# A change to a kernel

A Trainium2 kernel in raw Bass. Each change is traced through the code before it is run; then its result is given, and at the end why.

## The inputs

From the reference program:

~~~python
kernel_name = 'mk_adaln_d2_jaxref_r8_339e1a'
~~~

The reference program's inputs, by name, type and shape:

~~~text
L0_attn_x: float32 [2, 1024, 128]
L0_attn_W_in: float32 [512, 128]
L0_attn_conv_w: float32 [256, 4]
L0_attn_conv_b: float32 [256]
L0_attn_W_x: float32 [96, 256]
L0_attn_W_dt: float32 [256, 64]
L0_attn_b_dt: float32 [256]
L0_attn_A_log: float32 [256, 16]
L0_attn_D_param: float32 [256]
L0_attn_W_out: float32 [128, 256]
L0_ffn_router_w: float32 [8, 128]
L0_ffn_w1: float32 [8, 512, 128]
L0_ffn_b1: float32 [8, 512]
L0_ffn_w2: float32 [8, 128, 512]
L0_ffn_b2: float32 [8, 128]
L0_c: float32 [2, 128]
L0_wmod: float32 [128, 768]
L1_attn_rms_weight: float32 [128]
L1_attn_w_A: float32 [128, 128]
L1_attn_b_A: float32 [128]
L1_attn_w_x: float32 [128, 128]
L1_attn_w_sidegate: float32 [128, 128]
L1_attn_w_output: float32 [128, 128]
L1_attn_w_o: float32 [128, 128]
L1_ffn_router_w: float32 [16, 128]
L1_ffn_router_bias: float32 [16]
L1_ffn_bank_mag: float32 [16, 128, 256]
L1_ffn_bank_freq: float32 [16, 128, 256]
L1_ffn_bank_phase: float32 [16, 256]
L1_ffn_bank_down: float32 [16, 256, 128]
L1_ffn_norm_w: float32 [128]
L1_c: float32 [2, 128]
L1_wmod: float32 [128, 768]
~~~

## The kernel

This version passes the check below. Parts that the changes do not touch are left out, as marked.

~~~python
from contextlib import ExitStack
import concourse.bass as bass
from concourse import mybir
F32 = mybir.dt.float32
BF16 = mybir.dt.bfloat16
I32 = mybir.dt.int32
ALU = mybir.AluOpType
ACT = mybir.ActivationFunctionType
AX = mybir.AxisListType.X
P = 128
BATCH = 2
T = 2048
NTILE = T // P
CHUNK = 512
NCHUNK = T // CHUNK
CT = CHUNK // P
SEQ = T // BATCH
C = 128
DIN = 256
ND = DIN // P
# ... lines 21 to 53 left out
SA, CA, GA, SB, CB, GB = range(6)
TP, C_BANK, Y_BANK = 0, 0, 6
DECAY = ((0, 1), (2, 5))
FRONT, BACK = 3, 4
# ... lines 58 to 79 left out
K, NCONST = columns([("ident", P), ("tri", P), ("sel", NS), ("eiota", E1), ("jiota", ST1),
                     ("reset", E1 * NTILE)])
def adaln_two_layers(nc, x, consts, vecs, w_in, conv_rows, w_x, w_dt, w_out, w1, b1, w2, b2, wmod,
                     w4, wo, mf, phase, down, norm_w, rbias1, out):
# ... lines 84 to 91 left out
    with ctx:
# ... lines 93 to 110 left out
        h_tok = put("h_tok", [P, NTILE, C])
# ... lines 112 to 158 left out
        hR = put("hR", [P, CHUNK])
        nw_s = put("nw_s", [P, C])
        rb1_s = put("rb1_s", [P, E1])
# ... lines 162 to 166 left out
        b2_s, s_at = place("b2_s", [P, E0, C], at=e)
# ... lines 168 to 192 left out
        xcT, e = place("xcT", [P, 2, ND, CHUNK], at=e)
        zsT, e = place("zsT", [P, 2, ND, CHUNK], at=e)
        dtT, e = place("dtT", [P, 2, ND, CHUNK], at=e)
        uT, e = place("uT", [P, 2, ND, CHUNK], at=e)
# ... lines 197 to 210 left out
        b1_r, e1 = place("b1_r", [E0 * FK0, P], at=e1)
# ... lines 212 to 257 left out
        ps = ctx.enter_context(nc.psum_tensor("ps", [P, 8, CHUNK], F32))
        def bank(b, n=1):
            return ps[:, b, :] if n == 1 else ps[:, b:b + n, :]
# ... lines 261 to 263 left out
        def decay_of(g, d):
            return bank(DECAY[g % 2][d])
# ... lines 266 to 271 left out
            c, n = divmod(g, NS)
            return c * NS + (1 if n == 0 else n + 1 if n >= NS - 3 else n if n % 2 == 0 else n + 2)
        def conv_bank(c, d):
            return FRONT if c else (FRONT, 5)[d]
        def dbl_bank(c):
            return FRONT if c else 7
        def dt_bank(d):
            return (FRONT, BACK)[d]
        def out_bank(c):
            return BACK if c + 1 < NCHUNK else FRONT
        def z_bank(c, d):
# ... lines 283 to 291 stand in the diff
 "modT_ps prep_done y_scaled ln1 rs1 rms1 rs2 xhat1 t1_ps sq1 ss_ps xn1 o1_ps x1_added ln2 xhat2 t2_ps hT2 rows1 p4_ps p4_a p4_side p4_gate gated_y b_gated carried in_f1 "
 "xt_ps1 xt_sb1 freq_ps1 mag_ps1 up_abs1 mag_sb1 up_sb1 soft_e1 soft_l1 theta1 whole1 turned1 trig1 hid1 dn_ps1 dn_sb1 "
 "o_mix o_sq o_rstd o_final stored slots_ready back_ps spread padded counts_ready act_chain dve_chain pool_chain phase_ready bank_scaled w_scaled").split()
        S = {n: sem(n) for n in names}
        loaded = [sem(f"rows_loaded{u}") for u in range(XR)]
        gathered = [sem(f"gathered{c}") for c in range(NCHUNK)]
        b_loaded = [sem(f"b_loaded{u}") for u in range(BRING)]
        c_loaded = [sem(f"c_loaded{u}") for u in range(CRING)]
        saved = [sem(f"rows_out{u}") for u in range(XR)]
        w1_loaded = [sem(f"w1_loaded{u}") for u in range(WR)]
        mf_loaded = w1_loaded + [sem("mf_loaded")]
# ... lines 303 to 321 left out
        @block.sync
        def _(sp):
            sp.dma_start(vec[:, :], vecs).then_inc(S["in_small"], 16)
            sp.dma_start(cst[:, :], consts).then_inc(S["in_small"], 16)
            for c in range(NCHUNK):
                sp.dma_start(x_tok[:, c * CT:(c + 1) * CT, :], x_rows[:, c * CT:(c + 1) * CT, :]).then_inc(S["in_x"], 16)
            sp.dma_start(wmod_s[:, :, :], wmod).then_inc(S["in_wmod"], 16)
            for dst, src in ((win_s[:, :], w_in), (convr_s[:, :, :], conv_rows.partition_broadcast(P)),
                             (wx_s[:, :, :], w_x), (wdt_s[:, :], w_dt), (wout_s[:, :, :], w_out)):
                sp.dma_start(dst, src).then_inc(S["in_ssm"], 16)
            later = []
# ... lines 333 to 340 stand in the diff
            def save_rows(c):
                sp.wait_ge(S["h_ready"], NCHUNK + c + 1)
                rows = h_dram[1 + c * CHUNK:1 + (c + 1) * CHUNK, :].rearrange("(t p) c -> p t c", p=P)
                sp.dma_start(rows, h_tok[:, c * CT:(c + 1) * CT, :]).then_inc(S["h_saved"], 16)
            sp.wait_ge(S["zeros_set"], 1)
            sp.dma_start(h_dram[0:1, :], zero_s[0:1, :]).then_inc(S["h_saved"], 16)
            for c in range(NCHUNK):
                sp.wait_ge(S["bcf_ready"], c + 1)
                sp.dma_start(b_rows[c], bc_f[:, c % 2, :]).then_inc(S["b_rows_saved"], 16)
                sp.wait_ge(S["b_rows_saved"], 16 * (c + 1))
                for k in range(c * NS // 2, (c + 1) * NS // 2):
                    n = 2 * k - c * NS
                    if k >= BRING:
                        sp.wait_ge(S["bu_ready"], 2 * (k - BRING + 1))
                    sp.dma_start(b_sb[:, k % BRING, :, :], b_rows[c, n:n + 2, :].partition_broadcast(P)).then_inc(b_loaded[k % BRING], 16)
                    if k >= CRING:
                        sp.wait_ge(S["prod_pool"], k - CRING + 1)
                        sp.wait_ge(S["prod_ready"], k - CRING + 1)
# ... lines 359 to 365 stand in the diff
            sp.wait_ge(S["x_added"], NCHUNK)
            sp.dma_start(w4_s[:, :, :], w4).then_inc(S["in_l1"], 16)
            sp.dma_start(wo_s[:, :], wo).then_inc(S["in_l1"], 16)
            sp.wait_ge(S["tiles_ready"], 1)
            expert = experts(sp, 0)
            for j in range(ST0):
                e = expert(j)
                if j >= WR:
                    sp.wait_ge(S["up_ps0"], j - WR + 1)
                sp.dma_start(w1r[:, j % WR, :], w1[:, bass.ds(e, 1), :].rearrange("p a f -> p (a f)")).then_inc(w1_loaded[j % WR], 16)
                if WR <= j < WR + 2 * E1:
# ... lines 377 to 379 left out
                    else:
                        sp.dma_start(down_s[:, es, :, :], down[:, es, :, :]).then_inc(S["in_down"], 16)
# ... lines 382 to 435 left out
        def _(pool):
            chain = [0]
            def then(ins):
                chain[0] += 1
                ins.then_inc(S["pool_chain"], 1)
                pool.wait_ge(S["pool_chain"], chain[0])
# ... lines 442 to 468 left out
            pool.wait_ge(S["mod_ps"], 2 * BATCH)
            pool.memset(zero_s[:, :], 0.0).then_inc(S["zeros_set"], 1)
            pool.memset(hT[:, :, 0:PAD], 0.0).then_inc(S["pad_zeroed"], 1)
            pool.memset(ones_c[:, :], 1.0 / C).then_inc(S["pad_zeroed"], 1)
            def inputs(g):
                c, n = divmod(g, NS)
                if n == 0:
                    pool.wait_ge(S["dt_ready"], 2 * c + 2)
                k = g // 2
                pool.wait_ge(b_loaded[k % BRING], 16 * (k // BRING + 1))
                if g >= RING:
                    pool.wait_ge(S["scan_done"], 2 * (g - RING + 1))
                nc.gpsimd.tensor_tensor(bu[:, g % RING, :, :], uT[:, c % 2, :, :],
                                        b_sb[:, k % BRING, g % 2, :].unsqueeze(1).broadcast_to([P, ND, CHUNK]),
                                        ALU.mult).then_inc(S["bu_ready"], 1)
            def products(g):
                k = g // 2
                pool.wait_ge(c_loaded[k % CRING], 16 * (k // CRING + 1))
                pool.wait_ge(S["scan_done"], 2 * g + 2)
                if g >= RING:
                    pool.wait_ge(S["sum_done"], summed(g - RING))
                nc.gpsimd.tensor_tensor(prod[:, g % RING, :, :], hs[:, k % HRING, :, :],
                                        c_sb[:, k % CRING, 1, :].unsqueeze(1).broadcast_to([P, ND, CHUNK]),
                                        ALU.mult).then_inc(S["prod_pool"], 1)
            def router_rows(c):
                h = h_tok[:, c * CT:(c + 1) * CT, :]
                wide = lambda k: mod[:, 0, c // 2, k, :].unsqueeze(1).broadcast_to([P, CT, C])
                pool.wait_ge(S["hT_ps"], NCHUNK + c + 1)
                then(nc.gpsimd.tensor_tensor(h, h, wide(CB), ALU.mult))
                nc.gpsimd.tensor_tensor(h, h, wide(SB), ALU.add).then_inc(S["h_ready"], 1)
# ... lines 499 to 504 left out
            router_rows(NCHUNK - 1)
            pool.wait_ge(S["rows_ready"], 1)
            pool.wait_ge(S["h_saved"], 16 * (NCHUNK + 1))
# ... lines 508 to 513 left out
            def inverse_std(c, moments_done, done):
# ... lines 515 to 526 left out
            inverse_std(0, "ln1", "rs1")
            weigh_first(2)
            inverse_std(1, "ln1", "rs1")
            weigh_first(3)
            inverse_std(2, "ln1", "rs1")
            inverse_std(3, "ln1", "rs1")
            def spread_rows(c, k):
                pool.wait_ge(S["slots_ready"], c + 1)
                pool.wait_ge(S["rows1"], c + 1)
                for t in range(c * CT, (c + 1) * CT):
                    pool.indirect_dma_start(x_slots, bass.IndirectOffsetOnAxis(ap=slot_i[:, k, t:t + 1], axis=0),
                                            h_tok[:, t, :], None).then_inc(S["spread"], 16)
            inverse_std(0, "ln2", "rs2")
            inverse_std(1, "ln2", "rs2")
            inverse_std(2, "ln2", "rs2")
            spread_rows(0, 0)
            inverse_std(3, "ln2", "rs2")
# ... lines 544 to 551 left out
        def _(act):
            chain = [0]
            def then(ins):
                chain[0] += 1
                ins.then_inc(S["act_chain"], 1)
                act.wait_ge(S["act_chain"], chain[0])
# ... lines 558 to 567 left out
            act.wait_ge(S["in_small"], 32)
            act.wait_ge(S["consts_b"], 6)
            nc.scalar.activation(sc_wide[:, :, :], vec[:, V["c"]].unsqueeze(2).broadcast_to([P, 2 * BATCH, P]), ACT.Silu).then_inc(S["mod_silu"], 1)
# ... lines 571 to 574 left out
            def columns_first(c):
                act.wait_ge(S["hT_ps"], c + 1)
                act.wait_ge(S["pad_zeroed"], 1)
                nc.scalar.activation(chunk_of(hT, c), bank(TP), ACT.Copy).then_inc(S["hT_sb"], 1)
            def z_copy(c, d):
                if c >= 2:
                    act.wait_ge(S["y_ready"], c - 1)
                act.wait_ge(S["z_ps"], 2 * c + d + 1)
                nc.scalar.activation(zsT[:, c % 2, d, :], bank(z_bank(c, d)), ACT.Copy).then_inc(S["z_raw"], 1)
            def conv_copy(c, d):
                act.wait_ge(S["conv_ps"], 2 * c + d + 1)
                nc.scalar.activation(xcT[:, c % 2, d, :], bank(conv_bank(c, d)), ACT.Identity,
                                     bias=conv_b[:, d:d + 1]).then_inc(S["xc_raw"], 1)
            def silus(c):
                act.preload_act_table_set(SILU_TANH_SIN)
                if c < NCHUNK:
                    act.wait_ge(S["xc_raw"], 2 * c + 2)
                    nc.scalar.activation(xcT[:, c % 2, :, :], xcT[:, c % 2, :, :], ACT.Silu).then_inc(S["xc_ready"], 1)
                if c:
                    act.wait_ge(S["z_raw"], 2 * c)
                    nc.scalar.activation(zsT[:, (c - 1) % 2, :, :], zsT[:, (c - 1) % 2, :, :], ACT.Silu).then_inc(S["zs_ready"], 1)
                act.preload_act_table_set(LOG_EXP)
            def low_and_rows(c):
                b = dbl_bank(c)
                act.wait_ge(S["dbl_ps"], c + 1)
                if c >= 2:
                    act.wait_ge(S["b_rows_saved"], 16 * (c - 1))
                nc.scalar.activation(dtlow[:, :], ps[0:R, b, :], ACT.Copy).then_inc(S["dtlow_sb"], 1)
                nc.scalar.activation(bc_f[:, c % 2, :], ps[R:R + 2 * NS, b, :], ACT.Copy).then_inc(S["bcf_ready"], 1)
            def dt_parts(c, d):
                b = dt_bank(d)
                act.wait_ge(S["dt_ps"], 2 * c + d + 1)
                if c >= 2:
                    act.wait_ge(S["o_ps"], c - 1)
                if c:
                    act.wait_ge(S["dt_ready"], 2 * c)
                nc.scalar.activation(dtT[:, c % 2, d, :], bank(b), ACT.Relu, bias=b_dt[:, d:d + 1])
                nc.scalar.activation(softp[:, d, :], bank(b), ACT.Abs, bias=b_dt[:, d:d + 1]).then_inc(S["dt_taken"], 1)
            def dt_logs(c, d):
# ... lines 614 to 623 stand in the diff
                        act.wait_ge(S["carried"], carries(g - 1))
                    elif g >= 2:
                        act.wait_ge(S["scan_done"], 2 * g + d - 3)
                    nc.scalar.activation(decay_of(g, d), dtT[:, c % 2, d, :], ACT.Exp,
                                         scale=neg_a[:, d, n:n + 1]).then_inc(S["a_ready"], 1)
            def carry_out(g):
                c, n = divmod(g, NS)
                if g % 2:
                    act.wait_ge(S["scan_done"], 2 * g + 2)
                    last = hs[:, g // 2 % HRING, :, CHUNK - 1:CHUNK]
                else:
                    act.wait_ge(S["prod_ready"], g // 2 + 1)
                    last = even_states()[:, :, CHUNK - 1:CHUNK]
                nc.scalar.activation(carry[:, :, n:n + 1], last, ACT.Copy).then_inc(S["carried"], 1)
            def normed_rows(c):
                act.wait_ge(S["rs1"], c + 1)
                for t in range(CT):
                    ins = nc.scalar.activation(h_tok[:, c * CT + t, :], x_tok[:, c * CT + t, :], ACT.Identity,
                                               bias=ln_nmr[:, c, t:t + 1], scale=ln_rs[:, c, t:t + 1])
                ins.then_inc(S["xhat1"], 1)
            def columns_out(c):
# ... lines 645 to 654 stand in the diff
            conv_copy(0, 1)
            silus(0)
            columns_first(1)
            low_and_rows(0)
            columns_first(2)
            dt_parts(0, 0)
            dt_logs(0, 0)
            dt_parts(0, 1)
            dt_logs(0, 1)
            columns_first(3)
            act.wait_ge(S["modT_ps"], 1)
# ... lines 666 to 671 stand in the diff
                if c % 2 == 0 and g % 2:
                    carry_out(g - 1)
                if g + 1 < STEPS:
                    decays(g + 1)
                if c % 2 == 0 and g % 2:
                    carry_out(g)
                if g == 1:
                    z_copy(0, 0)
                    z_copy(0, 1)
                if n in before and c + 1 < NCHUNK:
# ... lines 682 to 692 stand in the diff
            nc.scalar.activation(phaseT[:, :, :], ps[:, C_BANK, PHASE_AT:PHASE_AT + FK1 * E1].rearrange("p (e k) -> p e k", k=FK1), ACT.Identity,
                                 bias=eps_s[:, 2:3], scale=1.0 / (2 * PI)).then_inc(S["phase_ready"], 1)
            nc.scalar.activation(b1T[:, :, :], ps[:, C_BANK, 0:FK0 * E0].rearrange("p (e k) -> p e k", k=FK0), ACT.Copy).then_inc(S["b1_ready"], 1)
            after[12](NCHUNK - 1)
            after[14](NCHUNK - 1)
            act.wait_ge(S["pick_exp"], 1)
            nc.scalar.activation(route[:, 8, 0:E0 * NTILE], route[:, 8, 0:E0 * NTILE], ACT.Exp).then_inc(S["pick_exp_done"], 1)
            for k in range(2):
                act.wait_ge(S["j_hot_ready"], k + 1)
                nc.scalar.activation(j_rows[:, k, ST0:2 * ST0, :], j_hot[:, k, 0:ST0, :], ACT.Copy,
                                     scale=p_next[:, 0:1]).then_inc(S["lo_ready"], 1)
            def copy_xt0(j):
                act.wait_ge(S["xt_ps0"], j + 3)
                nc.scalar.activation(xt0[:, j % 2, :], ps[:, j % 2, 0:P], ACT.Copy).then_inc(S["xt_sb0"], 1)
# ... lines 707 to 723 left out
            nc.scalar.activation(mf_s[:, :, H1:2 * H1], mf_s[:, :, H1:2 * H1], ACT.Copy, scale=1.0 / (2 * PI)).then_inc(S["bank_scaled"], 1)
            act.preload_act_table_set(LOG_EXP)
            def normed(c, rs_done, counted, done):
                act.wait_ge(S[rs_done], counted + c + 1)
                for t in range(CT):
                    ins = nc.scalar.activation(h_tok[:, c * CT + t, :], x_tok[:, c * CT + t, :], ACT.Identity,
                                               bias=ln_nmr[:, c, t:t + 1], scale=ln_rs[:, c, t:t + 1])
                ins.then_inc(S[done], 1)
            def columns_in(c):
# ... lines 733 to 735 left out
                nc.scalar.activation(chunk_of(hT, c), bank(XT1), ACT.Identity, bias=modT[:, b, 1:2], scale=modT[:, b, 0:1])
                if c:
                    act.wait_ge(S["ss_ps"], c)
                nc.scalar.activation(sq1[:, :], bank(XT1), ACT.Square, bias=modT[:, b, 1:2], scale=modT[:, b, 0:1]).then_inc(S["sq1"], 1)
            def rms_columns(c):
                act.wait_ge(S["ss_ps"], c + 1)
                then(nc.scalar.activation(xnT[:, c, :], bank(SQ1), ACT.Ln, bias=eps_s[:, 0:1]))
                nc.scalar.activation(xnT[:, c, :], xnT[:, c, :], ACT.Exp, scale=-0.5).then_inc(S["rms1"], 1)
            def columns_router(c):
                b = c // 2
                act.wait_ge(S["t2_ps"], c + 1)
                nc.scalar.activation(chunk_of(hT, c), bank(XT2), ACT.Identity, bias=modT[:, b, 3:4], scale=modT[:, b, 2:3]).then_inc(S["hT2"], 1)
            def sigmoids(c):
                cs = slice(c * CHUNK, (c + 1) * CHUNK)
                act.wait_ge(S["p4_ps"], 4 * c + 2)
                nc.scalar.activation(sideT[:, cs], bank(PS), ACT.Sigmoid).then_inc(S["p4_side"], 1)
# ... lines 752 to 754 left out
                nc.scalar.activation(aT[:, cs], bank(PA), ACT.Sigmoid, bias=vec[:, V["ba"]]).then_inc(S["p4_a"], 1)
                act.wait_ge(S["p4_ps"], 4 * c + 4)
                nc.scalar.activation(gateT[:, cs], bank(PG), ACT.Sigmoid).then_inc(S["p4_gate"], 1)
            def rows_out(c):
                act.wait_ge(S["back_ps"], c + 1)
                nc.scalar.activation(h_tok[:, c * CT:(c + 1) * CT, :].rearrange("p t c -> p (t c)"), bank((PS, PG)[c % 2]),
                                     ACT.Copy).then_inc(S["rows1"], 1)
# ... lines 762 to 796 left out
            def copy_xt1(p):
                n = len(pair(p)) * P
                act.wait_ge(S["xt_ps1"], 2 * p + len(pair(p)) + 2)
                nc.scalar.activation(xt1[:, p % 2, 0:n], ps[:, p % 2, 0:n], ACT.Copy).then_inc(S["xt_sb1"], 1)
# ... lines 801 to 808 left out
            def mag_copy(p):
# ... lines 810 to 813 left out
                nc.scalar.activation(mag[:, at:at + n, :].rearrange("p a h -> p (a h)"), ps[:, 3 + p % 2 * 2, 0:n * H1],
                                     ACT.Copy).then_inc(S["mag_sb1"], 1)
# ... lines 816 to 855 left out
            def weigh_second(c):
                act.wait_ge(gathered[c], 16 * 4)
                for t in range(c * CT, (c + 1) * CT):
                    ins = nc.scalar.activation(y1[0][:, t, :], y1[0][:, t, :], ACT.Copy, scale=wts[:, 0, t:t + 1])
# ... lines 860 to 868 left out
        def _(pe):
            def transposes(c):
                pe.wait_ge(S["h_ready"], c + 1)
                if c:
                    pe.wait_ge(S["hT_sb"], c)
                for t in range(CT):
                    last = nc.tensor.transpose(ps[:, TP, t * P:(t + 1) * P], h_tok[:, c * CT + t, :], ident)
                last.then_inc(S["hT_ps"], 1)
            def score_first(c):
                pe.wait_ge(S["hT_sb"], NCHUNK + c + 1)
                for t in range(CT):
                    last = nc.tensor.matmul(ps[:, BACK, t * E1:t * E1 + E0], hR[:, t * P:(t + 1) * P],
# ... lines 881 to 894 left out
                            pe.wait_ge(S["p_hot_ready"], 4 * l + 2 * k + t // (NTILE // 2) + 1)
                        last = nc.tensor.matmul(ps[:, b, 0:2 * st], p_hot[:, k, :, t], j_rows[:, k, 0:2 * st, t],
                                                start=k + t == 0, stop=k == 1 and t == NTILE - 1)
                last.then_inc(S["table_ps"], 1)
            pe.wait_ge(S["mod_silu"], 1)
            pe.wait_ge(S["in_wmod"], 16)
            pe.wait_ge(S["in_small"], 32)
            for lb, (q0, q1) in enumerate(((1, 2), (3, 4), (5, 6), (7, 0))):
                w = wmod_s[:, lb // BATCH, :]
                nc.tensor.matmul(bank(q0), sc_wide[:, lb, :], w[:, 0:CHUNK], start=True, stop=True)
                nc.tensor.matmul(ps[:, q1, 0:2 * C], sc_wide[:, lb, :], w[:, CHUNK:6 * C], start=True, stop=True).then_inc(S["mod_ps"], 1)
# ... lines 906 to 912 stand in the diff
                nc.tensor.matmul(bank(z_bank(c, d)), win_s[:, DIN + d * P:DIN + (d + 1) * P], hT[:, b, lo:lo + CHUNK],
                                 start=True, stop=True).then_inc(S["z_ps"], 1)
            def conv(c, d):
                pe.wait_ge(S["hT_sb"], c + 1)
                pe.wait_ge(S["w_scaled"], 1)
                if c:
                    pe.wait_ge(S["z_raw"], 2 * c) if d == 0 else pe.wait_ge(S["xc_raw"], 2 * c + 1)
                b, lo = c // 2, c % 2 * CHUNK
                for k in range(TAPS):
                    last = nc.tensor.matmul(bank(conv_bank(c, d)), wconv[:, k, d * P:(d + 1) * P], hT[:, b, lo + k:lo + k + CHUNK],
                                            start=k == 0, stop=k == TAPS - 1)
# ... lines 924 to 929 stand in the diff
            def dt_rows(c, d):
                if d == 0:
                    pe.wait_ge(S["dtlow_sb"], c + 1)
                    pe.wait_ge(S["bcf_ready"], c + 1)
                elif c >= 2:
                    pe.wait_ge(S["x_added"], c - 1)
                elif c == 1:
                    pe.wait_ge(S["z_raw"], 2)
                nc.tensor.matmul(bank(dt_bank(d)), wdt_s[:, d * P:(d + 1) * P], dtlow[:, :], start=True, stop=True).then_inc(S["dt_ps"], 1)
            def add_up(g):
                n = g % NS
                for d in range(ND):
                    last = nc.tensor.matmul(bank(Y_BANK + d), ident, prod[:, g % RING, d, :], start=n == 0, stop=n == NS - 1)
                last.then_inc(S["sum_done"], 1)
            def skip(c, d):
# ... lines 945 to 951 stand in the diff
                for t in range(CT):
                    for d in range(ND):
                        last = nc.tensor.matmul(ps[:, out_bank(c), t * P:(t + 1) * P], yT[:, d, t * P:(t + 1) * P],
                                                wout_g[:, c // 2, d, :], start=d == 0, stop=d == ND - 1)
                last.then_inc(S["o_ps"], 1)
# ... lines 957 to 968 stand in the diff
            transposes(0)
            pe.wait_ge(S["in_ssm"], 80)
            conv(0, 0)
            conv(0, 1)
            transposes(1)
            low_rows(0)
            transposes(2)
            dt_rows(0, 0)
            dt_rows(0, 1)
            transposes(3)
            z_half(0, 0)
            z_half(0, 1)
            for b in range(BATCH):
                for i, k in enumerate((CB, SB)):
                    last = nc.tensor.matmul(ps[:, Y_BANK, b * 2 + i:b * 2 + i + 1], mod[:, 0, b, k, :], ident[:, 0:1], start=True, stop=True)
            last.then_inc(S["modT_ps"], 1)
            pe.wait_ge(S["hT_sb"], NCHUNK)
            for k in range(PAIRS):
                c, m = divmod(k, NS // 2)
                if m in before and c + 1 < NCHUNK:
                    before[m](c + 1)
                if m == 4 and c + 1 < NCHUNK:
# ... lines 991 to 996 stand in the diff
                pe.wait_ge(S["prod_ready"], k + 1)
                if m == 0 and c:
                    pe.wait_ge(S["y_ready"], c)
                add_up(2 * k)
                if 0 < m < NS // 2 - 1:
                    pe.wait_ge(S["prod_pool"], k)
                    add_up(2 * k - 1)
                if m in (5, 6):
                    skip(c, m - 5)
                if m == NS // 2 - 1:
                    pe.wait_ge(S["prod_pool"], k + 1)
# ... lines 1008 to 1013 stand in the diff
            for b in range(BATCH):
                for i, k in enumerate((CA, SA, CB, SB)):
                    at = MOD_AT + b * 4 + i
                    last = nc.tensor.matmul(ps[:, C_BANK, at:at + 1], mod[:, 1, b, k, :], ident[:, 0:1], start=True, stop=True)
            last = nc.tensor.transpose(ps[:, C_BANK, PHASE_AT:PHASE_AT + FK1 * E1], phase_r[:, :], ident[0:FK1 * E1, 0:FK1 * E1])
            last.then_inc(S["modT_ps"], 1)
            rows_back(NCHUNK - 1)
            score_first(NCHUNK - 1)
            ranks(E0)
            table(0, ST0)
            def turn_x(j):
                pe.wait_ge(loaded[j % XR], 16 * (j // XR + 1))
                nc.tensor.transpose(ps[:, j % 2, 0:P], xl0[:, j % (2 * XR), :], ident).then_inc(S["xt_ps0"], 1)
# ... lines 1027 to 1047 left out
            pe.wait_ge(S["in_w1"], 16 * (E0 + 1))
# ... lines 1049 to 1060 left out
            def rows_in(c):
# ... lines 1062 to 1064 left out
                for t in range(CT):
                    last = nc.tensor.transpose(ps[:, XT1, t * P:(t + 1) * P], h_tok[:, c * CT + t, :], ident)
                last.then_inc(S["t1_ps"], 1)
            def mean_square(c):
# ... lines 1069 to 1071 left out
                nc.tensor.matmul(bank(SQ1), ones_c[:, :], sq1[:, :], start=True, stop=True).then_inc(S["ss_ps"], 1)
            def project_in(c, first=0, end=4):
                pe.wait_ge(S["xn1"], c + 1)
                for m, b, free in ((1, PX, "b_gated"), (2, PS, "p4_side"), (0, PA, "p4_a"), (3, PG, "p4_gate"))[first:end]:
                    if c:
                        pe.wait_ge(S[free], c)
                    nc.tensor.matmul(bank(b), w4_s[:, m, :], xnT[:, c, :], start=True, stop=True).then_inc(S["p4_ps"], 1)
# ... lines 1079 to 1089 left out
            def rows_router(c):
# ... lines 1091 to 1093 left out
                for t in range(CT):
                    last = nc.tensor.transpose(ps[:, XT2, t * P:(t + 1) * P], h_tok[:, c * CT + t, :], ident)
# ... lines 1096 to 1105 left out
            def rows_modulated(c):
# ... lines 1107 to 1111 left out
                for t in range(CT):
                    last = nc.tensor.transpose(ps[:, (PS, PG)[c % 2], t * P:(t + 1) * P], h[:, t * P:(t + 1) * P], ident)
# ... lines 1114 to 1165 left out
            def turn_pair(p):
                done, base = slots_loaded(p)
                pe.wait_ge(done, base + 16 * len(pair(p)))
                for j in pair(p):
                    nc.tensor.transpose(ps[:, p % 2, j % 2 * P:(j % 2 + 1) * P], xl1[:, j % (2 * XR), :], ident).then_inc(S["xt_ps1"], 1)
# ... lines 1171 to 1197 left out
            pe.wait_ge(S["in_down"], 16 * E1)
# ... lines 1199 to 1212 left out
        def _(dve):
            chain = [0]
            def then(ins):
                chain[0] += 1
                ins.then_inc(S["dve_chain"], 1)
                dve.wait_ge(S["dve_chain"], chain[0])
# ... lines 1219 to 1231 left out
            def modulate(c, scale, shift):
                h = h_tok[:, c * CT:(c + 1) * CT, :]
                wide = lambda k: mod[:, 0, c // 2, k, :].unsqueeze(1).broadcast_to([P, CT, C])
                then(nc.vector.tensor_tensor(h, h, wide(scale), ALU.mult))
                nc.vector.tensor_tensor(h, h, wide(shift), ALU.add).then_inc(S["h_ready"], 1)
            def norm_scale(c):
                dve.wait_ge(S["ln_rstd"], c + 1)
                for t in range(CT):
                    ins = nc.vector.tensor_scalar(h_tok[:, c * CT + t, :], x_tok[:, c * CT + t, :], ln_mean[:, c, t:t + 1],
                                                  ln_rs[:, c, t:t + 1], ALU.subtract, ALU.mult)
                then(ins)
                modulate(c, CA, SA)
            def inverse_std(c):
# ... lines 1245 to 1253 stand in the diff
                then(ins)
                for t in range(CT):
                    ins = nc.vector.bn_aggr(ln_mv[:, c, t, :], stats[:, t, :])
                ins.then_inc(S[done], 1)
            def take_logits(c):
                dve.wait_ge(S["logit_ps"], c + 1)
                src = ps[:, BACK, 0:CT * E1].rearrange("p (t e) -> p t e", e=E1)[:, :, 0:E0]
                dst = route[:, 0, 0:E0 * NTILE].rearrange("p (e t) -> p t e", t=NTILE)[:, c * CT:(c + 1) * CT, :]
                nc.vector.tensor_copy(dst, src).then_inc(S["logit_sb"], 1)
                dve.wait_ge(S["logit_sb"], c + 1)
            def best_second(c):
# ... lines 1265 to 1273 left out
                nc.vector.tensor_tensor(te(0), ps[:, SCORE[c % 2], 0:CT * E1].rearrange("p (t e) -> p t e", e=E1), over_t(rb1_s[:, :]),
# ... lines 1275 to 1423 left out
            dve.wait_ge(S["in_small"], 32)
            then(nc.vector.tensor_scalar(tri_b[:, :], cst[:, K["tri"]], -1.0, 1.0, ALU.mult, ALU.add))
            for d in range(ND):
                nc.vector.tensor_scalar(diag_d[:, d, :], ident, d_skip[:, d:d + 1], None, ALU.mult)
            dve.wait_ge(S["neg_ready"], 1)
            nc.vector.tensor_scalar(neg_a[:, :, :], neg_a[:, :, :], -1.0, None, ALU.mult).then_inc(S["neg_ready"], 1)
            for c in range(NCHUNK):
                dve.wait_ge(S["in_x"], 16 * NCHUNK)
                norm_stats(c)
            for lb, (q0, q1) in enumerate(((1, 2), (3, 4), (5, 6), (7, 0))):
                dve.wait_ge(S["mod_ps"], lb + 1)
                m = mod[:, lb // BATCH, lb % BATCH, :, :].rearrange("p k c -> p (k c)")
                nc.vector.tensor_copy(m[:, 0:CHUNK], bank(q0))
                ins = nc.vector.tensor_copy(m[:, CHUNK:6 * C], ps[:, q1, 0:2 * C])
            ins.then_inc(S["mod_done"], 1)
            dve.wait_ge(S["mod_done"], 1)
            every = mod[:, :, :, :, :].rearrange("p l b k c -> p (l b) k c")
            for k in (CA, CB):
                then(nc.vector.tensor_scalar(every[:, :, k, :], every[:, :, k, :], 1.0, None, ALU.add))
            norm_scale(0)
            dve.wait_ge(S["in_ssm"], 80)
# ... lines 1445 to 1449 left out
                g = every[:, :, k, :]
                s0 = prod[:, 0, 0, :].rearrange("p (a c) -> p a c", a=4)
                s1 = prod[:, 0, 1, :].rearrange("p (a c) -> p a c", a=4)
                nc.vector.tensor_scalar(s0, g, 0.0, 2.0, ALU.is_ge, ALU.mult)
                then(nc.vector.scalar_tensor_tensor(out=s1, in0=g, scalar=-1.0, in1=g, op0=ALU.mult, op1=ALU.max))
                nc.vector.tensor_scalar(s0, s0, 1.0, None, ALU.subtract)
                then(nc.vector.tensor_scalar(s1, s1, 0.25, None, ALU.max))
                then(nc.vector.tensor_tensor(g, s0, s1, ALU.mult))
            for b in range(BATCH):
                then(nc.vector.tensor_tensor(wout_g[:, b, :, :], wout_s[:, :, :],
                                             mod[:, 0, b, GA, :].unsqueeze(1).broadcast_to([P, ND, C]), ALU.mult))
# ... lines 1461 to 1468 stand in the diff
                    dve.wait_ge(S["bu_ready"], g + 1)
                    if g >= RING and g % 2:
                        dve.wait_ge(S["carried"], carries(g - RING + 1))
                        dve.wait_ge(S["prod_pool"], (g - RING) // 2 + 1)
                    if c % 2:
                        dve.wait_ge(S["carried"], carries(g))
                dve.wait_ge(S["a_ready"], 2 * g + d + 1)
                out = hs[:, g // 2 % HRING, d, :] if g % 2 else decay_of(g, d)
                nc.vector.tensor_tensor_scan(out, decay_of(g, d), bu[:, g % RING, d, :], carry[:, d, n:n + 1] if c % 2 else 0.0,
                                             ALU.mult, ALU.add).then_inc(S["scan_done"], 1)
            def products(g):
                k = g // 2
                dve.wait_ge(c_loaded[k % CRING], 16 * (k // CRING + 1))
                dve.wait_ge(S["scan_done"], 2 * g + 2)
                if g >= RING:
                    dve.wait_ge(S["sum_done"], summed(g - RING))
                nc.vector.tensor_tensor(prod[:, g % RING, :, :], even_states(),
                                        c_sb[:, k % CRING, 0, :].unsqueeze(1).broadcast_to([P, ND, CHUNK]),
                                        ALU.mult).then_inc(S["prod_ready"], 1)
            def gate_y(c):
                dve.wait_ge(S["sum_done"], (c + 1) * NS)
                dve.wait_ge(S["zs_ready"], c + 1)
                if c:
                    dve.wait_ge(S["o_ps"], c)
                nc.vector.tensor_tensor(yT[:, :, :], bank(Y_BANK, 2), zsT[:, c % 2, :, :], ALU.mult).then_inc(S["y_ready"], 1)
            def add_x(c):
                dve.wait_ge(S["o_ps"], c + 1)
                xs = x_tok[:, c * CT:(c + 1) * CT, :]
                nc.vector.tensor_tensor(xs, xs, bank(out_bank(c)).rearrange("p (t c) -> p t c", c=C), ALU.add).then_inc(S["x_added"], 1)
# ... lines 1498 to 1504 stand in the diff
            then(nc.vector.tensor_reduce(p_next[:, :], cst[:, K["tri"]], axis=AX, op=ALU.add))
            then(nc.vector.tensor_scalar(p_next[:, :], p_next[:, :], -1.0, float(P), ALU.mult, ALU.add))
            then(nc.vector.tensor_scalar(spare[:, :], cst[:, K["jiota"]], float(P), float(2 * T), ALU.mult, ALU.add))
            then(nc.vector.tensor_scalar(spare[:, :], spare[:, :], p_next[:, 0:1], None, ALU.add))
            for g in range(STEPS):
                c, n = divmod(g, NS)
                scan(g, 0)
                scan(g, 1)
                if g % 2 == 0:
                    products(g)
                if n == 1 and c >= 2:
# ... lines 1516 to 1518 left out
                if n in after and c:
                    after[n](c - 1)
            gate_y(NCHUNK - 1)
            take_logits(NCHUNK - 2)
            scales(ST0)
            add_x(NCHUNK - 1)
            inverse_std(NCHUNK - 1)
# ... lines 1526 to 1532 left out
            dve.wait_ge(S["in_w1"], 16 * (E0 + 1))
            dve.wait_ge(S["b1_ready"], 1)
            dve.sem_inc(S["dn_sb0"], 2)
            def second_half(j):
                e = expert(j)
                dve.wait_ge(S["up_ps0"], j + 1)
                for k in range(FK0 // 2, FK0):
                    ins = nc.vector.tensor_scalar(ht0[:, j % 2, k * P:(k + 1) * P], ps[:, 4 + j % 2, k % 2 * P:(k % 2 + 1) * P],
                                                  b1T[:, bass.ds(e, 1), k], 0.0, ALU.add, ALU.max)
                ins.then_inc(S["second_sb0"], 1)
            def bias_down(j):
                e = expert(j)
                dve.wait_ge(S["dn_ps0"], j + 1)
                if j >= XR:
                    dve.wait_ge(saved[j % XR], 16 * (j // XR))
# ... lines 1548 to 1554 stand in the diff
                then(nc.vector.tensor_scalar(w4_s[:, :, :], w4_s[:, :, :], vec[:, V["rmsw"]], None, ALU.mult))
                ga = mod[:, 1, :, GA, :]
                then(nc.vector.tensor_tensor(wo_g[:, :, :], ga, wo_s[:, :].unsqueeze(1).broadcast_to([P, BATCH, C]), ALU.mult))
                nc.vector.tensor_tensor(diag_g[:, :, :], ga, ident.unsqueeze(1).broadcast_to([P, BATCH, P]), ALU.mult).then_inc(S["prep_done"], 1)
            dve.wait_ge(S["tiles_ready"], 1)
            expert = experts(dve, 0)
            second_half(0)
            for j in range(ST0):
                if j + 1 < ST0:
                    second_half(j + 1)
                bias_down(j)
                if j == XR // 2:
# ... lines 1567 to 1569 left out
            def mix(c, l, y, o):
                if l == 0:
                    dve.wait_ge(S["y_scaled"], c + 1)
                elif c < 2:
# ... lines 1574 to 1593 left out
            def gated_scan(c):
                cs = slice(c * CHUNK, (c + 1) * CHUNK)
                dve.wait_ge(S["p4_side"], c + 1)
                nc.vector.tensor_tensor(bT[:, cs], bank(PX), sideT[:, cs], ALU.mult).then_inc(S["b_gated"], 1)
# ... lines 1598 to 1603 left out
            def attention_in(c):
                xs = x_tok[:, c * CT:(c + 1) * CT, :]
                dve.wait_ge(S["o1_ps"], c + 1)
                nc.vector.tensor_tensor(xs, xs, bank(BK1).rearrange("p (t c) -> p t c", c=C), ALU.add).then_inc(S["x1_added"], 1)
                dve.wait_ge(S["x1_added"], c + 1)
                moments(c, "ln2")
            experts_in(0)
            experts_in(1)
            experts_in(2)
            rms_scale(0)
            experts_in(3)
            rms_scale(1)
            rms_scale(2)
            rms_scale(3)
            gated_scan(0)
            gated_scan(1)
            attention_in(0)
# ... lines 1621 to 1627 stand in the diff
            best_second(1)
            best_second(2)
            best_second(3)
            nc.vector.tensor_tensor(route[:, 8, 0:NTILE], m12[:, 1, :], m12[:, 0, :], ALU.subtract).then_inc(S["pick_exp"], 1)
            totals = ps[:, RANK1[(NCHUNK - 1) % 2], CT * E1:(CT + 1) * E1]
            then(nc.vector.tensor_copy(count_f[TAB:TAB + 1, :], totals[TAB:TAB + 1, :]))
            two = count_f[TAB:TAB + 1, :].rearrange("p (g i) -> p i g", i=2)
            nc.vector.scalar_tensor_tensor(out=count_i[TAB:TAB + 1, :], in0=two[:, 1, :], scalar=float(COUNT), in1=two[:, 0, :],
                                           op0=ALU.mult, op1=ALU.add).then_inc(S["counts_ready"], 1)
            tile_ends(E1, totals)
            tile_list(1, E1, ST1)
# ... lines 1639 to 1714 left out
            nc.vector.tensor_tensor(mod[:, 1, :, GB, :], mod[:, 1, :, GB, :], nw_s[:, :].unsqueeze(1).broadcast_to([P, BATCH, C]),
# ... lines 1716 to 1732 left out
def kernel(**inputs):
# ... lines 1734 to 1748 left out
    consts[:, K["ident"]] = part == col
# ... lines 1750 to 1754 left out
    arrays = {
# ... lines 1756 to 1764 left out
        "b1": w["L0_ffn_b1"],
        "w2": w["L0_ffn_w2"].reshape(E0, C, FK0, P).transpose(3, 0, 2, 1),
        "b2": w["L0_ffn_b2"],
# ... lines 1768 to 1773 left out
        "norm_w": w["L1_ffn_norm_w"],
        "rbias1": w["L1_ffn_router_bias"],
# ... lines 1776 to 1786 left out
~~~

## The check

Each version is built for the chip and then run in the instruction-level simulator with its race detector on. The run must end, and the outputs must be finite and agree with the reference within bounds. A version can fail by a data race, a semaphore race, a deadlock, NaN or inf, wrong values, a read of memory that it has not written, or a refusal by the build. The simulator fills memory that was never written with NaN and refuses most reads of bytes that still belong to an earlier tile.

## Change 1, to the kernel above

~~~diff
--- before.py
+++ after.py
@@ -283,9 +283,9 @@
             return FRONT if c else (FRONT, BACK)[d]
         ident = cst[:, K["ident"]]
         conv_b, b_dt, d_skip = vec[:, V["convb"]], vec[:, V["bdt"]], vec[:, V["dskip"]]
-        names = ("in_small in_x in_wmod in_ssm in_w1 in_b1 in_l1 in_nw in_down zeros_set h_saved mod_silu mod_ps mod_done "
+        names = ("in_small in_x in_wmod in_ssm in_w1 in_b1 in_l1 in_down zeros_set h_saved mod_silu mod_ps mod_done "
  "consts_b ln_stats ln_rstd h_ready hT_ps hT_sb conv_ps z_ps xc_ready zs_ready dbl_ps dtlow_sb "
- "dt_ps dt_taken softp_done dt_ready bcf_ready b_rows_saved z_raw xc_raw a_ready bu_ready scan_done prod_ready prod_pool "
+ "dt_ps dt_taken softp_done dt_ready dt_copied rows_ps0 bcf_ready b_rows_saved z_raw xc_raw a_ready bu_ready scan_done prod_ready prod_pool "
  "sum_done y_ready o_ps x_added logit_ps logit_sb neg_ready pad_zeroed "
  "mask_ready rank_ps pick_exp pick_exp_done tiles_ready j_hot_ready p_hot_ready hi_ready lo_ready table_ps rows_ready "
  "xt_ps0 xt_sb0 up_ps0 first_sb0 second_sb0 dn_ps0 dn_sb0 b1_ready "
@@ -333,8 +333,8 @@
             for e in range(E0):
                 es = slice(e, e + 1)
                 later += [(w2_s[:, es, :, :], w2[:, es, :, :], "in_w1")]
-            later += [(b2_s[:, :, :], b2.partition_broadcast(P), "in_w1"), (nw_s[:, :], norm_w.partition_broadcast(P), "in_nw"),
-                      (rb1_s[:, :], rbias1.partition_broadcast(P), "in_nw"), (b1_r[:, :], b1.rearrange("e (k p) -> (e k) p", p=P), "in_b1"),
+            later += [(b2_s[:, :, :], b2.partition_broadcast(P), "in_w1"), (nw_s[:, :], norm_w.partition_broadcast(P), "in_l1"),
+                      (rb1_s[:, :], rbias1.partition_broadcast(P), "in_l1"), (b1_r[:, :], b1.rearrange("e (k p) -> (e k) p", p=P), "in_b1"),
                       (phase_r[:, :], phase.rearrange("e (k p) -> (e k) p", p=P), "in_b1")]
             sp.sem_inc(S["xt_ps0"], 2)
             sp.sem_inc(S["xt_ps1"], 2)
@@ -359,7 +359,7 @@
                     sp.dma_start(c_sb[:, k % CRING, :, :], b_rows[c, NS + n:NS + n + 2, :].partition_broadcast(P)).then_inc(c_loaded[k % CRING], 16)
                     for dst, src, done in later[k - 4:k - 3] if k >= 4 else ():
                         sp.dma_start(dst, src).then_inc(S[done], 16)
-                    if n == 4 and c >= 2:
+                    if n == 14 and c >= 2:
                         save_rows(c - 2)
             save_rows(NCHUNK - 2)
             save_rows(NCHUNK - 1)
@@ -614,10 +614,13 @@
                 act.wait_ge(S["dt_taken"], 2 * c + d + 1)
                 then(nc.scalar.activation(softp[:, d, :], softp[:, d, :], ACT.Exp, scale=-1.0))
                 nc.scalar.activation(bank(dt_bank(d)), softp[:, d, :], ACT.Ln, bias=1.0).then_inc(S["softp_done"], 1)
+            def dt_copy(c, d):
+                act.wait_ge(S["dt_ready"], 2 * c + d + 1)
+                nc.scalar.activation(dtT[:, c % 2, d, :], bank(dt_bank(d)), ACT.Copy).then_inc(S["dt_copied"], 1)
             def decays(g):
                 c, n = divmod(g, NS)
                 if n == 0:
-                    act.wait_ge(S["dt_ready"], 2 * c + 2)
+                    act.wait_ge(S["dt_copied"], 2 * c + 2)
                 for d in range(ND):
                     if g % 2 == 0 and g >= 2:
                         act.wait_ge(S["prod_ready"], g // 2)
@@ -645,10 +648,15 @@
                 act.wait_ge(S["hT_ps"], NCHUNK + c + 1)
                 if c:
                     act.wait_ge(S["logit_ps"], c)
+                    act.wait_ge(S["rows_ps0"], c)
                 b = c // 2
                 nc.scalar.activation(hR[:, :], bank(BACK), ACT.Identity, bias=modT0[:, b, 1:2], scale=modT0[:, b, 0:1]).then_inc(S["hT_sb"], 1)
+            def router_rows(c):
+                act.wait_ge(S["rows_ps0"], c + 1)
+                nc.scalar.activation(h_tok[:, c * CT:(c + 1) * CT, :].rearrange("p t c -> p (t c)"), bank(FRONT), ACT.Copy).then_inc(S["h_ready"], 1)
             before = {2: lambda c: conv_copy(c, 0), 4: lambda c: conv_copy(c, 1), 7: low_and_rows, 9: lambda c: dt_parts(c, 0),
-                      11: lambda c: dt_logs(c, 1), 13: lambda c: z_copy(c, 0), 15: lambda c: z_copy(c, 1)}
+                      11: lambda c: dt_logs(c, 1), 12: lambda c: dt_copy(c, 0), 13: lambda c: dt_copy(c, 1), 14: lambda c: z_copy(c, 0),
+                      15: lambda c: z_copy(c, 1)}
             after = {8: lambda c: rstd(1, c), 12: normed_rows, 14: columns_out}
             columns_first(0)
             conv_copy(0, 0)
@@ -666,6 +674,8 @@
             nc.scalar.activation(modT0[:, :, :], ps[:, Y_BANK, 0:BATCH * 2].rearrange("p (b k) -> p b k", k=2), ACT.Copy)
             act.wait_ge(S["neg_ready"], 2)
             act.wait_ge(S["hT_sb"], NCHUNK)
+            dt_copy(0, 0)
+            dt_copy(0, 1)
             decays(0)
             for g in range(STEPS):
                 c, n = divmod(g, NS)
@@ -682,11 +692,14 @@
                     before[n](c + 1)
                 if n == 5:
                     silus(c + 1)
+                if n == 6 and c >= 2:
+                    router_rows(c - 2)
                 if n == 10 and c + 1 < NCHUNK:
                     dt_logs(c + 1, 0)
                     dt_parts(c + 1, 1)
                 if n in after and c:
                     after[n](c - 1)
+            router_rows(NCHUNK - 2)
             after[8](NCHUNK - 1)
             act.wait_ge(S["modT_ps"], 2)
             nc.scalar.activation(modT[:, :, :], ps[:, C_BANK, MOD_AT:MOD_AT + BATCH * 4].rearrange("p (b k) -> p b k", k=4), ACT.Copy)
@@ -906,7 +919,7 @@
             pe.wait_ge(S["mod_done"], 1)
             def z_half(c, d):
                 if d == 0 or c == 0:
-                    pe.wait_ge(S["dt_ready"], 2 * c + d + 1)
+                    pe.wait_ge(S["dt_copied"], 2 * c + d + 1)
                 else:
                     pe.wait_ge(S["z_raw"], 2 * c + 1)
                 b, lo = c // 2, c % 2 * CHUNK + PAD
@@ -924,6 +937,8 @@
                 last.then_inc(S["conv_ps"], 1)
             def low_rows(c):
                 pe.wait_ge(S["xc_ready"], c + 1)
+                if c + 1 == NCHUNK:
+                    pe.wait_ge(S["h_ready"], NCHUNK + 1)
                 for d in range(ND):
                     last = nc.tensor.matmul(ps[0:R + 2 * NS, dbl_bank(c), :], wx_s[:, d, :], xcT[:, c % 2, d, :], start=d == 0, stop=d == ND - 1)
                 last.then_inc(S["dbl_ps"], 1)
@@ -945,7 +960,9 @@
                 nc.tensor.matmul(bank(Y_BANK + d), diag_d[:, d, :], xcT[:, c % 2, d, :], start=False, stop=False)
             def project_out(c):
                 if c + 1 < NCHUNK:
-                    pe.wait_ge(S["dt_ready"], 2 * c + 4)
+                    pe.wait_ge(S["dt_copied"], 2 * c + 4)
+                else:
+                    pe.wait_ge(S["h_ready"], NCHUNK + c)
                 if c and c + 1 < NCHUNK:
                     pe.wait_ge(S["logit_sb"], c)
                 pe.wait_ge(S["y_ready"], c + 1)
@@ -957,12 +974,23 @@
             def rows_back(c):
                 pe.wait_ge(S["xhat1"], c + 1)
                 if c + 2 < NCHUNK:
-                    pe.wait_ge(S["dt_ready"], 2 * c + 6)
+                    pe.wait_ge(S["dt_copied"], 2 * c + 6)
                 if c + 1 == NCHUNK:
                     pe.wait_ge(S["logit_sb"], c)
                 for t in range(CT):
                     last = nc.tensor.transpose(ps[:, BACK, t * P:(t + 1) * P], h_tok[:, c * CT + t, :], ident)
                 last.then_inc(S["hT_ps"], 1)
+            def rows_forth(c):
+                pe.wait_ge(S["hT_sb"], NCHUNK + c + 1)
+                if c == 0:
+                    pe.wait_ge(S["xc_raw"], 2 * NCHUNK)
+                elif c == 1:
+                    pe.wait_ge(S["z_raw"], 2 * NCHUNK)
+                else:
+                    pe.wait_ge(S["h_ready"], NCHUNK + c)
+                for t in range(CT):
+                    last = nc.tensor.transpose(ps[:, FRONT, t * P:(t + 1) * P], hR[:, t * P:(t + 1) * P], ident)
+                last.then_inc(S["rows_ps0"], 1)
             before = {0: lambda c: conv(c, 0), 1: lambda c: conv(c, 1), 3: low_rows, 4: lambda c: dt_rows(c, 0),
                       6: lambda c: z_half(c, 0), 7: lambda c: z_half(c, 1)}
             after = {2: project_out, 6: rows_back}
@@ -991,6 +1019,8 @@
                     dt_rows(c + 1, 1)
                 if m in after and c:
                     after[m](c - 1)
+                if m == 2 and c >= 2:
+                    rows_forth(c - 2)
                 if m == NS // 2 - 1:
                     pe.wait_ge(S["prod_pool"], k)
                     add_up(2 * k - 1)
@@ -1008,6 +1038,7 @@
                     add_up(2 * k + 1)
                 if m == NS // 2 - 1 and c:
                     score_first(c - 1)
+            rows_forth(NCHUNK - 2)
             project_out(NCHUNK - 1)
             pe.wait_ge(S["in_b1"], 32)
             nc.tensor.transpose(ps[:, C_BANK, 0:FK0 * E0], b1_r[:, :], ident[0:FK0 * E0, 0:FK0 * E0])
@@ -1245,9 +1276,6 @@
                 dve.wait_ge(S["ln_rstd"], NCHUNK + c + 1)
                 nc.vector.scalar_tensor_tensor(out=ln_nmr[:, c, :], in0=ln_mv[:, c, :, 0], scalar=-1.0, in1=ln_rs[:, c, :],
                                                op0=ALU.mult, op1=ALU.mult).then_inc(S["rs1"], 1)
-            def router_rows(c):
-                dve.wait_ge(S["hT_ps"], NCHUNK + c + 1)
-                modulate(c, CB, SB)
             def moments(c, done):
                 for t in range(CT):
                     ins = nc.vector.bn_stats(stats[:, t, :], x_tok[:, c * CT + t, :])
@@ -1461,8 +1489,8 @@
             def dt_and_u(c, d):
                 q = c % 2
                 dve.wait_ge(S["softp_done"], 2 * c + d + 1)
-                then(nc.vector.tensor_tensor(dtT[:, q, d, :], dtT[:, q, d, :], bank(dt_bank(d)), ALU.add))
-                nc.vector.tensor_tensor(uT[:, q, d, :], dtT[:, q, d, :], xcT[:, q, d, :], ALU.mult).then_inc(S["dt_ready"], 1)
+                then(nc.vector.tensor_tensor(bank(dt_bank(d)), dtT[:, q, d, :], bank(dt_bank(d)), ALU.add))
+                nc.vector.tensor_tensor(uT[:, q, d, :], bank(dt_bank(d)), xcT[:, q, d, :], ALU.mult).then_inc(S["dt_ready"], 1)
             def scan(g, d):
                 c, n = divmod(g, NS)
                 if d == 0:
@@ -1498,7 +1526,7 @@
                 dve.wait_ge(S["x_added"], c + 1)
                 moments(c, "ln_stats")
             before = {11: lambda c: dt_and_u(c, 0), 12: lambda c: dt_and_u(c, 1)}
-            after = {2: gate_y, 6: add_x, 9: inverse_std, 15: router_rows}
+            after = {2: gate_y, 6: add_x, 9: inverse_std}
             norm_scale(3)
             dt_and_u(0, 0)
             dt_and_u(0, 1)
@@ -1548,7 +1576,7 @@
                 nc.vector.tensor_tensor(ys0[:, j % XR, :], ps[:, 6 + j % 2, 0:C], b2_s[:, bass.ds(e, 1), :].rearrange("p a c -> p (a c)"),
                                         ALU.add).then_inc(S["dn_sb0"], 1)
             def attention_weights():
-                dve.wait_ge(S["in_l1"], 32)
+                dve.wait_ge(S["in_l1"], 64)
                 dve.memset(inner_f[:, :], 0.0)
                 nc.vector.tensor_copy(under_b[:, :], cst[:, K["tri"]])
                 then(nc.vector.tensor_scalar(eiota_big[:, :], cst[:, K["eiota"]], BIG, None, ALU.add))
@@ -1621,7 +1649,6 @@
             gated_scan(2)
             attention_in(1)
             gated_scan(3)
-            dve.wait_ge(S["in_nw"], 32)
             best_second(0)
             attention_in(2)
             attention_in(3)
~~~

### Trace

1. The diff, in order.
   - Names: `in_nw` goes; `dt_copied` and `rows_ps0` arrive.
   - SP: the `nw_s` and `rb1_s` loads now increment `in_l1`; `save_rows(c - 2)` moves from n == 4 to n == 14.
   - ACT: `dt_copy` (PSUM bank 3 or 4 to `dtT`); `decays` waits on `dt_copied`; `columns_out` also waits on `rows_ps0`; ACT `router_rows` copies bank 3 to `h_tok`. `before` gains entries 12 and 13, and `z_copy(c, 0)` moves from 13 to 14. `dt_copy(0, 0)` and `dt_copy(0, 1)` stand before `decays(0)`, with `router_rows` calls at n == 6 and after the loop.
   - PE: `z_half`, `project_out` and `rows_back` wait on `dt_copied`; `low_rows` and the last `project_out` gain `h_ready` waits; `rows_forth` transposes `hR` into bank 3.
   - DVE: `router_rows` goes, with its `hT_ps` wait and `after` entry 15; `dt_and_u` writes dt into the bank; `attention_weights` waits for 64 on `in_l1`; the `in_nw` wait goes.

2. `in_l1`. Four DMAs of 16 increment it: `nw_s`, `rb1_s`, `w4_s` and `wo_s`. The wait is for 64, the full sum, so no partial completion meets it. `attention_weights` is called in lines left out; its `prep_done` increment places it among the preparations for layer 1. DVE's `best_second(0)` reads `rb1_s`. Whether the call precedes it cannot be read in full, since lines 1567 to 1569 are left out, though the `if j == XR // 2:` above them stands in the first expert loop, before `best_second`. Nothing printed contradicts that.

3. `dt_and_u`. The first instruction reads `dtT` from SBUF and the bank from PSUM, and writes the bank. One PSUM tensor input and an fp32 output are legal for VectorE under the Trainium skill's page on PSUM. `then` waits for completion before the second instruction reads the bank. `dt_ready` is on the second, so `dt_copy` reads the bank and overwrites `dtT` only after both are done. Is the ACT source legal? ACT reads PSUM and writes SBUF, so yes. Closed for data hazards.

4. Who increments `dt_copied`, and when first? It is a new name, so every use is in the diff. The only increment is in `dt_copy`: `nc.scalar.activation(dtT[...], bank(dt_bank(d)), ACT.Copy).then_inc(S["dt_copied"], 1)`. Its calls are `dt_copy(0, 0)` and `dt_copy(0, 1)` before `decays(0)`, and the `before` entries at n = 12 and 13 inside the step loop.

5. ACT's program at the first trip, in order: `columns_first(3)`; `act.wait_ge(S["modT_ps"], 1)`; the copy into `modT0`; `act.wait_ge(S["neg_ready"], 2)`; `act.wait_ge(S["hT_sb"], NCHUNK)`; `dt_copy(0, 0)`; `dt_copy(0, 1)`; `decays(0)`. Thus `dt_copied` stays at 0 until `modT_ps` reaches 1.

6. PE's program at the same place: `transposes(3)`, `z_half(0, 0)`, `z_half(0, 1)`, then the four `modT` matmuls into bank 6 ending in `last.then_inc(S["modT_ps"], 1)`. In `z_half(0, 0)` the test `d == 0 or c == 0` holds, so the wait is `pe.wait_ge(S["dt_copied"], 2 * 0 + 0 + 1)`, which is 1. In `z_half(0, 1)` it is 2.

7. Can `modT_ps` reach 1 another way? The printed increments are the one after `z_half(0, 1)` and one after the step loop, on the same PE queue and later. Both stand behind the blocked wait. No unseen line is altered by the diff, and in the version before it `z_half(0, 0)` waited on `dt_ready`, which DVE raises from `softp_done` without needing `modT_ps`. That independence made the old order run.

8. Can PE pass the wait? The wait is in PE's own instruction stream, and the matmuls come after it. The Trainium skill's TensorE page says that matmuls start and complete in program order and that only weight loads are pulled ahead, so the `modT` matmuls cannot overtake `z_half(0, 0)`. Could ACT pass its own wait? ScalarE's queue is strict FIFO by the same page, so `dt_copy(0, 0)` cannot overtake the `modT0` copy. The cycle is closed: PE needs `dt_copied` >= 1 from ACT, and ACT needs `modT_ps` >= 1 from PE.

9. Is the point reached, with nothing failing before it? Up to there PE runs `conv`, `low_rows(0)` and `dt_rows(0, *)`. The new `h_ready` wait in `low_rows` applies only for c = 3. ACT runs `dt_parts` and `dt_logs` for chunk 0, giving `softp_done` 1 and 2. DVE then executes `dt_and_u(0, 0)` and `dt_and_u(0, 1)` in banks 3 and 4. No new PE or ACT access touches those banks before the stop, so no race shows earlier. The new operands are those of plain fp32 copies, an add, a multiply and transposes that fit their engines, which gives the build no evident reason to refuse.

10. The remaining places, briefly.
    - `rows_forth(0)` at c = 2, m = 2 waits for `xc_raw` 8, raised at ACT n = 4. `router_rows(0)` at n = 6 then raises `h_ready` to 5, which frees `low_rows(3)` at m = 3 before `low_and_rows(3)` at n = 7.
    - Does Pool's `router_rows(3)` race ACT's increments of `h_ready`? It waits for `hT_ps` 8, which follows `project_out(3)`, and that waits for `h_ready` 7. Ordered.
    - In the steady loop `dt_copy(c + 1, 1)` at n = 13 precedes `rows_back` into bank 4, which waits for the full `dt_copied` count. Closed.

11. Weighing. Steps 5 to 8 give a circular wait between PE and ACT before the first scan step, on every schedule. It does not depend on timing or on a left-out line. The forecast is that PE stops at `z_half(0, 0)`, ACT stops at `modT_ps`, and DVE, Pool and SP then run dry behind them: a deadlock.

Verdict before the run: it deadlocks (chance of passing: 2 in 100).

### Result

The version deadlocked.

~~~text
DeadlockException: Deadlock detected!
simulate(): machine quiescent with 33 timeline(s) still parked — deadlock:
  Core 0: ACT waits for PE, PE waits for ACT.
  Core 0: ACT is stuck at I-3362 (Activation, kernel.py:674): modT_ps (Sem167) is 0 and must be >= 1. PE I-5521
~~~

## Trying a fix

Steps 5 to 8 found it: ACT is stuck at kernel.py:674, the `modT0` copy, with `modT_ps` 0 where 1 is needed; the text is cut at PE I-5521. Both chunk-0 `dt_copy` calls must precede ACT's `modT_ps` wait, which leaves PE's program and bank guards intact.

~~~diff
--- before.py
+++ after.py
@@ -671,10 +671,10 @@
             dt_logs(0, 1)
             columns_first(3)
+            dt_copy(0, 0)
+            dt_copy(0, 1)
             act.wait_ge(S["modT_ps"], 1)
             nc.scalar.activation(modT0[:, :, :], ps[:, Y_BANK, 0:BATCH * 2].rearrange("p (b k) -> p b k", k=2), ACT.Copy)
             act.wait_ge(S["neg_ready"], 2)
             act.wait_ge(S["hT_sb"], NCHUNK)
-            dt_copy(0, 0)
-            dt_copy(0, 1)
             decays(0)
             for g in range(STEPS):
~~~

The copies need only `dt_ready` 1 and 2, which DVE raises from `softp_done` without `modT_ps`. PE then passes both `z_half` calls and raises `modT_ps`. Counts and bank guards stay unchanged. The hidden risk is the later `rows_forth`, `router_rows` and `h_ready` order, which traces clean in the printed lines, and the `in_l1` total of 64, since another wait on it may stand in a left-out line. A pass is likely. Chance of passing: 84 in 100.

The patched version passed the check.

The run confirms that ACT and PE leave the setup and that the whole change passes in the simulator; the patched version was not run on a chip. The patch cures the fault, adds no wait and gives up only `modT0`'s place before the copies. "must precede" is too strong: PE's `modT` matmuls, moved to between `transposes(3)` and `z_half(0, 0)`, would also open the circle by the printed lines. The `mod_done` wait alone would not cover them, since DVE adds 1 to the `CB` rows of `mod` after that increment; the `h_ready` waits in `transposes` do.

## Why change 1 failed

The deciding rule comes from the code and the Trainium skill's TensorE page: each engine meets its waits in program order, ScalarE's queue is strict FIFO and matmuls keep program order. Before the change `z_half` waited on `dt_ready`, which DVE raises after `softp_done`, without `modT_ps`. The skill's page on debugging hangs names unsatisfiable semaphore waits as a cause, so a chip would hang too (not run).

The trace in hindsight. Steps 5 to 8 decided it, and the message bears them out. The figures of step 10 hold when recounted: `xc_raw` 8, `h_ready` 5 and 7, `hT_ps` 8.

The result bears out step 9: the build accepted the operands and no race was reported first. The order in step 2 rested on left-out lines, and the failing run ended before it and before the places of step 10. Only the pass of the patched version bears on those, in the simulator, and it showed no second fault.

To carry over. When a wait is moved from a semaphore of one engine to one raised by another, list what that second engine waits for before its increment, and check, in the prologue and in the loop, whether any of it comes, directly or through other engines, from the waiting engine's later instructions.
